# Attention pair pipeline reordered on ScalarE, VectorE and TensorE: probability transposes and their hi/lo splits moved between the score tiles

A Trainium2 kernel in raw Bass, reviewed for correctness before it was run.

## The reference

~~~python
import numpy as np
import jax
import jax.numpy as jnp
def _softmax(x, axis=-1):
    return jax.nn.softmax(x, axis=axis)
def _gelu(x):
    return jax.nn.gelu(x, approximate=True)
def _silu(x):
    return jax.nn.silu(x)
def _sigmoid(x):
    return jax.nn.sigmoid(x)
def _layernorm(x, axis=-1, eps=1e-05):
    m = jnp.mean(x, axis=axis, keepdims=True)
    v = jnp.var(x, axis=axis, keepdims=True)
    return (x - m) / jnp.sqrt(v + eps)
def _scatter_add(tgt, idx, src, axis=0):
    return tgt.at[idx].add(src)
def _segment_sum(src, seg, n):
    return jax.ops.segment_sum(src, seg, n)
kernel_name = 'mk_macaron_d1_jaxref_r8_b4170c'
def setup_inputs(seed: int=0):
    np.random.seed(seed)
    _w = jnp.asarray
    def _L0_attn_setup():
        import jax, jax.numpy as jnp
        import numpy as np
        DIM = 128
        HEADS = 16
        DIM_HEAD = 64
        INNER = HEADS * DIM_HEAD
        def _attention(x, ln_gamma, ln_beta, w_qkv, w_out, b_out):
            b, n, _ = x.shape
            scale = DIM_HEAD ** (-0.5)
            mu = jnp.mean(x, axis=-1, keepdims=True)
            var = jnp.var(x, axis=-1, keepdims=True)
            xn = (x - mu) / jnp.sqrt(var + 1e-05) * ln_gamma + ln_beta
            qkv = jnp.einsum('bnd,ed->bne', xn, w_qkv)
            q, k, v = jnp.split(qkv, 3, axis=-1)
            reshape = lambda t: t.reshape(b, n, HEADS, DIM_HEAD).transpose(0, 2, 1, 3)
            q, k, v = (reshape(q) * scale, reshape(k), reshape(v))
            sim = jnp.einsum('bhid,bhjd->bhij', q, k)
            mask_value = -jnp.finfo(sim.dtype).max
            causal = jnp.triu(jnp.ones((n, n), dtype=bool), k=1)
            sim = jnp.where(causal, mask_value, sim)
            sim = sim - jax.lax.stop_gradient(jnp.max(sim, axis=-1, keepdims=True))
            attn = jax.nn.softmax(sim, axis=-1)
            out = jnp.einsum('bhij,bhjd->bhid', attn, v)
            out = out.transpose(0, 2, 1, 3).reshape(b, n, INNER)
            return jnp.einsum('bne,de->bnd', out, w_out) + b_out
        key = jax.random.key(seed)
        ks = jax.random.split(key, 6)
        x = jax.random.normal(ks[0], (2, 256, DIM), dtype=jnp.float32)
        ln_gamma = jnp.ones((DIM,), dtype=jnp.float32)
        ln_beta = jnp.zeros((DIM,), dtype=jnp.float32)
        w_qkv = jax.random.normal(ks[1], (3 * INNER, DIM), dtype=jnp.float32) * DIM ** (-0.5)
        w_out = jax.random.normal(ks[2], (DIM, INNER), dtype=jnp.float32) * INNER ** (-0.5)
        b_out = jax.random.normal(ks[3], (DIM,), dtype=jnp.float32) * 0.02
        return {'x': x, 'ln_gamma': ln_gamma, 'ln_beta': ln_beta, 'w_qkv': w_qkv, 'w_out': w_out, 'b_out': b_out}
    _L0_attn_in = _L0_attn_setup()
    def _L0_ffn_setup():
        import jax, jax.numpy as jnp
        import numpy as np
        DIM = 128
        HIDDEN = 384
        SCALE = 1.0 / 127.0
        def _dequant(w_int, dtype):
            return w_int.astype(dtype) * jnp.asarray(SCALE, dtype)
        key = jax.random.key(seed)
        k_x, k_g, k_u, k_d = jax.random.split(key, 4)
        x = jax.random.normal(k_x, (4, 256, DIM), dtype=jnp.float32)
        w_gate = jax.random.randint(k_g, (HIDDEN, DIM), -127, 128, dtype=jnp.int32)
        w_up = jax.random.randint(k_u, (HIDDEN, DIM), -127, 128, dtype=jnp.int32)
        w_down = jax.random.randint(k_d, (DIM, HIDDEN), -127, 128, dtype=jnp.int32)
        return {'x': x, 'w_gate': w_gate, 'w_up': w_up, 'w_down': w_down}
    _L0_ffn_in = _L0_ffn_setup()
    _d = {'L0_attn_x': _L0_attn_in['x'], 'L0_attn_ln_gamma': _L0_attn_in['ln_gamma'], 'L0_attn_ln_beta': _L0_attn_in['ln_beta'], 'L0_attn_w_qkv': _L0_attn_in['w_qkv'], 'L0_attn_w_out': _L0_attn_in['w_out'], 'L0_attn_b_out': _L0_attn_in['b_out'], 'L0_ffn_w_gate': _L0_ffn_in['w_gate'], 'L0_ffn_w_up': _L0_ffn_in['w_up'], 'L0_ffn_w_down': _L0_ffn_in['w_down']}
    _x0 = _d['L0_attn_x']
    _d['L0_attn_x'] = jax.random.normal(jax.random.fold_in(jax.random.key(seed), 1), (8, 512, 128), dtype=_x0.dtype)
    del _x0
    return _d
def reference(L0_attn_x, L0_attn_ln_gamma, L0_attn_ln_beta, L0_attn_w_qkv, L0_attn_w_out, L0_attn_b_out, L0_ffn_w_gate, L0_ffn_w_up, L0_ffn_w_down):
    def _L0_attn_ref(x, ln_gamma, ln_beta, w_qkv, w_out, b_out):
        import jax, jax.numpy as jnp
        import numpy as np
        DIM = 128
        HEADS = 16
        DIM_HEAD = 64
        INNER = HEADS * DIM_HEAD
        def _attention(x, ln_gamma, ln_beta, w_qkv, w_out, b_out):
            b, n, _ = x.shape
            scale = DIM_HEAD ** (-0.5)
            mu = jnp.mean(x, axis=-1, keepdims=True)
            var = jnp.var(x, axis=-1, keepdims=True)
            xn = (x - mu) / jnp.sqrt(var + 1e-05) * ln_gamma + ln_beta
            qkv = jnp.einsum('bnd,ed->bne', xn, w_qkv)
            q, k, v = jnp.split(qkv, 3, axis=-1)
            reshape = lambda t: t.reshape(b, n, HEADS, DIM_HEAD).transpose(0, 2, 1, 3)
            q, k, v = (reshape(q) * scale, reshape(k), reshape(v))
            sim = jnp.einsum('bhid,bhjd->bhij', q, k)
            mask_value = -jnp.finfo(sim.dtype).max
            causal = jnp.triu(jnp.ones((n, n), dtype=bool), k=1)
            sim = jnp.where(causal, mask_value, sim)
            sim = sim - jax.lax.stop_gradient(jnp.max(sim, axis=-1, keepdims=True))
            attn = jax.nn.softmax(sim, axis=-1)
            out = jnp.einsum('bhij,bhjd->bhid', attn, v)
            out = out.transpose(0, 2, 1, 3).reshape(b, n, INNER)
            return jnp.einsum('bne,de->bnd', out, w_out) + b_out
        return _attention(x, ln_gamma, ln_beta, w_qkv, w_out, b_out)
    def _L0_ffn_ref(x, w_gate, w_up, w_down):
        import jax, jax.numpy as jnp
        import numpy as np
        DIM = 128
        HIDDEN = 384
        SCALE = 1.0 / 127.0
        def _dequant(w_int, dtype):
            return w_int.astype(dtype) * jnp.asarray(SCALE, dtype)
        wg = _dequant(w_gate, x.dtype)
        wu = _dequant(w_up, x.dtype)
        wd = _dequant(w_down, x.dtype)
        gate = jnp.einsum('bsd,hd->bsh', x, wg)
        up = jnp.einsum('bsd,hd->bsh', x, wu)
        h = jax.nn.silu(gate) * up
        return jnp.einsum('bsh,dh->bsd', h, wd)
    x = L0_attn_x
    x = x + 0.5 * _L0_ffn_ref(_layernorm(x, axis=-1), L0_ffn_w_gate, L0_ffn_w_up, L0_ffn_w_down)
    x = x + _L0_attn_ref(_layernorm(x, axis=-1), L0_attn_ln_gamma, L0_attn_ln_beta, L0_attn_w_qkv, L0_attn_w_out, L0_attn_b_out)
    x = x + 0.5 * _L0_ffn_ref(_layernorm(x, axis=-1), L0_ffn_w_gate, L0_ffn_w_up, L0_ffn_w_down)
    return x
_drawn_inputs = setup_inputs
def setup_inputs(seed=0):
    import zlib
    import numpy as np
    out = dict(_drawn_inputs(seed))
    spreads = {'L0_attn_ln_gamma': (1.0, 0.6), 'L0_attn_ln_beta': (0.0, 0.8)}
    factors = {'L0_attn_w_qkv': 8.0, 'L0_attn_w_out': 8.0, 'L0_attn_b_out': 200.0}
    for name, (base, spread) in spreads.items():
        noise = np.random.default_rng([zlib.crc32(name.encode()), seed]).standard_normal(out[name].shape)
        drawn = base * np.exp(spread * noise) if base else spread * noise
        out[name] = jnp.asarray(drawn.astype(out[name].dtype))
    for name, factor in factors.items():
        out[name] = (out[name] * factor).astype(out[name].dtype)
    return out
~~~

## The kernel before

This version passed the check below.

Parts that the change does not touch are left out, as marked.

~~~python
import concourse.bass as bass
from concourse import mybir
from contextlib import ExitStack
def macaron_block_kernel(nc, x, ln_gamma, ln_beta, w_qkv, w_out, b_out, w_gate, w_up, w_down, out):
    fp32, fp32r, bf16, i32 = mybir.dt.float32, mybir.dt.float32r, mybir.dt.bfloat16, mybir.dt.int32
    ALU, ACT, AX = mybir.AluOpType, mybir.ActivationFunctionType, mybir.AxisListType
    P = 128
    BATCH, SEQ, D = x.shape
    assert D == P
    QT = SEQ // P
    INNER = w_out.shape[1]
    DH = 64
    HEADS = INNER // DH
    PAIRS = HEADS // 2
    HID = w_gate.shape[0]
    HJ = HID // P
    assert HJ == 3
    SCALE_INT8 = 1.0 / 127.0
    SM_SCALE = DH ** -0.5
    EPS = 1e-5
    MASKED = -3.0e38
    WJ = 3 * HJ
    NPREP = 13
    POFF = [0, P, 3 * P, 6 * P]
    PCOLS = 10 * P
    TOFF = [0, 4 * P, 7 * P]
    TCOLS = 9 * P
    TGROUPS = [(0, 4, [(0, q) for q in range(4)]),
# ... lines 29 to 33 left out
    with ctx:
        def sb(name, shape, dt=fp32):
            return ctx.enter_context(nc.sbuf_tensor(name, shape, dt))
        def sem(name):
            return ctx.enter_context(nc.semaphore(name))
# ... lines 39 to 52 left out
        woT = sb("woT", [P, INNER])
        m_hi = sb("m_hi", [P, HEADS * P], fp32r)
        m_lo = sb("m_lo", [P, HEADS * P], fp32r)
        n_hi = sb("n_hi", [P, HEADS * P], fp32r)
        n_lo = sb("n_lo", [P, HEADS * P], fp32r)
        xres = sb("xres", [P, BATCH * QT, D])
        xa_hi = sb("xa_hi", [P, BATCH * SEQ], fp32r)
        xa_lo = sb("xa_lo", [P, BATCH * SEQ], fp32r)
        KINDS = ("ffn", "attn")
        VAR_EPS = {"ffn": (1.0, EPS), "attn": (1.0 + EPS, EPS * EPS)}
# ... lines 63 to 88 left out
        pt3 = [sb(f"pt3_{h}", [P, P]) for h in range(2)]
        negm = sb("negm", [P, 2, QT])
        rsum = sb("rsum", [P, 2, QT])
        rrec = sb("rrec", [P, 2, QT])
        prob = [wqkv_sb[:, :, :].rearrange("p r d -> p (r d)")[:, h * PCOLS:(h + 1) * PCOLS] for h in range(2)]
        pt_hi = [sb(f"pt_hi{h}", [P, TCOLS], fp32r) for h in range(2)]
        pt_lo = [sb(f"pt_lo{h}", [P, TCOLS], fp32r) for h in range(2)]
        bank = [ctx.enter_context(nc.psum_tensor(f"bank{i}", [P, SEQ], fp32)) for i in range(8)]
# ... lines 97 to 101 left out
        SBANK = {3: (b_s3, lambda h: 0), 2: (b_s2, lambda h: 0), 1: (b_s01, lambda h: 2 * P), 0: (b_s01, lambda h: h * P)}
        S_ORDER = [(0, 3), (0, 2), (0, 0), (1, 3), (1, 2), (1, 1)]
        E_ORDER = [(0, 3), (0, 2), (0, 1), (0, 0), (1, 0), (1, 3), (1, 2), (1, 1)]
        NS, NE = len(S_ORDER), len(E_ORDER)
        def s_count(n, h, q):
            return NS * n + S_ORDER.index((0, 0) if (h, q) in ((0, 1), (1, 0)) else (h, q)) + 1
        def e_count(n, h, q):
            return NE * n + E_ORDER.index((h, q)) + 1
        s_ld_ffn, s_ld_x0, s_ld_x = sem("ld_ffn"), sem("ld_x0"), sem("ld_x")
        s_ld_attn, s_ld_vec = sem("ld_attn"), sem("ld_vectors")
# ... lines 112 to 127 left out
        s_t, s_u, s_xhi, s_xlo = sem("t_done"), sem("u_done"), sem("tu_hi"), sem("tu_lo")
        s_s, s_max, s_exp, s_rc, s_nrm = sem("scores"), sem("maxima"), sem("exps"), sem("recips"), sem("probs")
        s_T, s_phi, s_plo, s_pv = sem("probsT"), sem("pt_hi"), sem("pt_lo"), sem("pv")
        s_y, s_yb, s_fin = sem("attn_yT"), sem("attn_back"), sem("attn_added")
        s_out = sem("stored")
        s_held = sem("held")
# ... lines 134 to 141 left out
        def attention_loop(eng, pair):
            pair(0, 0, 0, tail=False)
            with eng.Fori(0, BATCH - 1) as b:
                with eng.Fori(0, PAIRS // 2 - 1) as j:
                    pair(1, b, b * PAIRS + 2 * j + 1)
                    pair(0, b, b * PAIRS + 2 * j + 2)
                pair(1, b, b * PAIRS + (PAIRS - 1))
                pair(0, b + 1, b * PAIRS + PAIRS, done=b)
            with eng.Fori(0, PAIRS // 2 - 1) as j:
                pair(1, BATCH - 1, 2 * j + (1 + (BATCH - 1) * PAIRS))
                pair(0, BATCH - 1, 2 * j + (2 + (BATCH - 1) * PAIRS))
            pair(1, BATCH - 1, BATCH * PAIRS - 1, nxt=False)
        def ffn_phase(step, eng, m0, prepare):
            attn = prepare is not None
            last = BATCH - 1
            step(0, m0, prev=False, prev2=False, attn=attn)
            if attn:
                step(1, m0 + 1, prev2=False)
                step(2, m0 + 2)
            with eng.Fori(3 if attn else 1, last - 1) as c:
                step(c, c + m0, prev2=attn, attn=attn)
            step(last - 1, m0 + last - 1, nxt2=False, prev2=attn, attn=attn)
# ... lines 164 to 169 left out
        def _(sp):
# ... lines 171 to 177 left out
            def stage_m(j, n):
                if not isinstance(n, int):
                    sp.wait_ge(s_t, 2 * n)
                else:
                    sp.wait_ge(s_pl, 7)
                sp.dma_start(m_st[:, 0, :].bitcast(fp32), m_hi[:, bass.ds(j * 2 * P, 2 * P)].bitcast(fp32)).then_inc(s_mst, 16)
                sp.dma_start(m_st[:, 1, :].bitcast(fp32), m_lo[:, bass.ds(j * 2 * P, 2 * P)].bitcast(fp32)).then_inc(s_mst, 16)
            def stage_x(b):
                if not isinstance(b, int):
                    sp.wait_ge(s_u, 2 * PAIRS * b)
                else:
                    sp.wait_ge(s_xal, 1)
                sp.dma_start(xv[:, 0, :].bitcast(fp32), seq_slice(xa_hi, b).bitcast(fp32)).then_inc(s_xv, 16)
                sp.dma_start(xv[:, 1, :].bitcast(fp32), seq_slice(xa_lo, b).bitcast(fp32)).then_inc(s_xv, 16)
                if not isinstance(b, int):
                    sp.wait_ge(s_s, NS * PAIRS * b)
                else:
                    sp.wait_ge(s_up, HJ * BATCH)
                sp.dma_start(xq[0][:, :].bitcast(fp32), seq_slice(xa_hi, b).bitcast(fp32)).then_inc(s_xq, 16)
# ... lines 197 to 212 left out
        def _(pool):
# ... lines 214 to 232 left out
            def attn_lo(i):
                pool.wait_ge(s_xah, i + 1)
                pool.tensor_tensor(seq_slice(xa_lo, i), xa_f[:, :], seq_slice(xa_hi, i).bitcast(fp32),
                                   ALU.subtract).then_inc(s_xal, 1)
            def ffn_step(c, m, cur=True, nxt=True, nxt2=True, prev=True, prev2=True, attn=True):
                if nxt2:
                    pool.wait_ge(s_xn["ffn"], m + 2)
                    factors("ffn", m + 2)
                if cur and attn:
                    pool.wait_ge(s_hh, HJ * m + 2)
                    pool.tensor_tensor(h_lo[:, 1, :], h_f[:, 1, :], h_hi[:, 1, :].bitcast(fp32),
                                       ALU.subtract).then_inc(s_hl1, 1)
                if prev and attn:
                    if prev2:
                        pool.wait_ge(s_xn["attn"], c - 1)
# ... lines 248 to 254 left out
            def normalise(n, h, q):
                cols = prob[h][:, POFF[q]:POFF[q] + P * (q + 1)]
                pool.wait_ge(s_rc, e_count(n, h, q))
                pool.sem_inc(s_held, 1)
                pool.tensor_scalar(cols, cols, rrec[:, h, q:q + 1], 1.0, ALU.mult, ALU.mult).then_inc(s_nrm, 1)
            with pool.Fori(0, BATCH * PAIRS - 1) as n:
                for h, q in E_ORDER:
                    normalise(n, h, q)
            for h, q in E_ORDER[0:5]:
                normalise(BATCH * PAIRS - 1, h, q)
            factors("ffn", BATCH)
            for h, q in E_ORDER[5:]:
                normalise(BATCH * PAIRS - 1, h, q)
            pool.wait_ge(s_xn["ffn"], BATCH + 1)
            factors("ffn", BATCH + 1)
            ffn_phase(ffn_step, pool, BATCH, None)
        @block.scalar
        def _(act):
# ... lines 273 to 283 left out
            def norm(k, i, src):
                act.wait_ge(s_nmr[k], i + 1)
                for t in range(QT):
                    last = act.activation(xn[k][:, t, :], src(t), ACT.Identity, bias=nmr[k][:, t:t + 1],
                                          scale=rstd[k][:, t:t + 1])
                last.then_inc(s_xn[k], 1)
            def input_hi(m):
                act.wait_ge(s_xT, m + 1)
                act.activation(xT_hi[:, :], b_xT[:, :], ACT.Copy).then_inc(s_xh, 1)
            def attn_norm(i):
                if not isinstance(i, int) or i > 0:
                    act.wait_ge(s_xaT, i)
                norm("attn", i, tile_of(i))
# ... lines 297 to 299 left out
            def attn_y(b):
                act.wait_ge(s_pv, HEADS * (b + 1))
                act.activation(yT[:, :], b_y[:, :], ACT.Identity, bias=bout[:, :], scale=1.0).then_inc(s_y, 1)
            def load_table(func):
                act.activation(table[:, :], minus_half[:, 0:1], func)
            def ffn_step(c, m, cur=True, nxt=True, nxt2=True, prev=True, prev2=True, attn=True):
                last_phase_begins = isinstance(m, int) and m == BATCH and not attn
                def hidden(j):
                    act.wait_ge(s_gate, HJ * m + (j + 1))
                    act.activation(silu_g[:, j % 2, :], b_g[j % 2][:, :], ACT.Silu).then_inc(s_silu, 1)
                def hidden_hi(j):
                    act.wait_ge(s_h, HJ * m + (j + 1))
# ... lines 312 to 333 left out
                if nxt2:
                    norm("ffn", m + 2, tile_of(c + 2))
                if prev2:
                    attn_hi(c - 2)
            def prepare_m_wo():
                for i in range(4):
                    act.wait_ge(s_pp, i + 4)
                    act.activation(four_heads(m_hi, i), four(bank[i + 3]), ACT.Copy, scale=SM_SCALE).then_inc(s_ph, 1)
                for i in range(2):
                    act.wait_ge(s_pp, i + 8)
                    act.activation(woT[:, i * SEQ:(i + 1) * SEQ], bank[i][:, :], ACT.Copy).then_inc(s_ph, 1)
            def prepare_n():
                for i in range(4):
                    act.wait_ge(s_pp, i + 10)
                    act.activation(four_heads(n_hi, i), four(bank[i + 3]), ACT.Copy).then_inc(s_ph, 1)
            def prepare():
                prepare_m_wo()
                attn_norm(BATCH - 1)
                load_table(ACT.Exp)
                prepare_n()
                attn_hi(BATCH - 1)
            norm("ffn", 0, tile_of(0))
            act.wait_ge(s_zero, 2)
            load_table(ACT.Silu)
            input_hi(0)
            norm("ffn", 1, tile_of(1))
            ffn_phase(ffn_step, act, 0, prepare)
            def pt_split(h, k, groups):
                if groups[0] == 0 and (not isinstance(k, int) or k > 1):
                    act.wait_ge(s_pv, k - 1)
                for g in groups:
                    off, w = TGROUPS[g][0], P * TGROUPS[g][1]
                    act.wait_ge(s_T, 3 * k + (g + 1))
                    act.activation(pt_hi[h][:, off:off + w], b_t[g % 2][:, 0:w], ACT.Copy).then_inc(s_phi, 1)
            def softmax(h, n):
                for eh, q in (E_ORDER[0:5] if h == 0 else E_ORDER[5:8]):
                    if not isinstance(n, int) or n > 0:
                        if q == 3:
                            act.wait_ge(s_T, 6 * n - 3 + 3 * h)
                        if (eh, q) == (1, 0):
                            act.wait_ge(s_T, 6 * n - 2)
                    sbank, off = SBANK[q]
                    act.wait_ge(s_max, s_count(n, eh, q))
                    act.activation(prob[eh][:, POFF[q]:POFF[q] + P * (q + 1)],
                                   sbank[:, off(eh):off(eh) + P * (q + 1)],
                                   ACT.Exp, bias=negm[:, eh, q:q + 1], scale=1.0,
                                   accum_out=rsum[:, eh, q:q + 1]).then_inc(s_exp, 1)
            def scores_side(m):
                for h in range(2):
                    act.wait_ge(s_t, 2 * m + (h + 1))
                    if not isinstance(m, int) or m > 0:
                        act.wait_ge(s_s, NS * m - (3 if h == 0 else 0))
                    act.activation(t_hi[:, :, h, :], four(b_x[h]), ACT.Copy).then_inc(s_xhi, 1)
            def values_hi(buf, n, i):
                act.wait_ge(s_u, 2 * n + (i + 1))
                rows, w = (slice(0, 2), slice(2, 3))[i], (2 - i) * 2 * P
                act.activation(u_hi[buf][:, rows, :, :].rearrange("p k h d -> p (k h d)"),
                               b_x[i][:, 0:w], ACT.Copy).then_inc(s_xhi, 1)
            def pair(i, b, n, tail=True, done=None, nxt=True):
                if tail:
                    pt_split(1, 2 * n - 1, (2,))
                softmax(0, n)
                values_hi(i, n, 0)
                values_hi(i, n, 1)
                if done is not None:
                    attn_y(done)
                pt_split(0, 2 * n, (0, 1, 2))
                softmax(1, n)
                if nxt:
                    scores_side(n + 1)
                else:
                    norm("ffn", BATCH, tile_of(0))
                    load_table(ACT.Silu)
                pt_split(1, 2 * n + 1, (0, 1))
            scores_side(0)
            attention_loop(act, pair)
            input_hi(BATCH)
            pt_split(1, BATCH * HEADS - 1, (2,))
            ffn_phase(ffn_step, act, BATCH, None)
        @block.vector
        def _(dve):
            def stats_tiles(k, src):
                dve.sem_inc(s_held, 1)
                for t in range(QT):
                    last = dve.bn_stats(bnst[k][:, t, :], src(t))
                last.then_inc(s_st[k], 1)
            def stats_merge(k, i):
                dve.wait_ge(s_st[k], i + 1)
                dve.sem_inc(s_held, 1)
                for t in range(QT):
                    last = dve.bn_aggr(bnmv[k][:, t, :], bnst[k][:, t, :])
                last.then_inc(s_mv[k], 1)
            def stats_end(k, i):
                if not isinstance(i, int) or i > 0:
                    dve.wait_ge(s_nmr[k], i)
                dve.wait_ge(s_mv[k], i + 1)
                dve.tensor_scalar(negmean[k][:, :], bnmv[k][:, :, 0], -1.0, None, ALU.mult)
                dve.tensor_scalar(vareps[k][:, :], bnmv[k][:, :, 1], *VAR_EPS[k], ALU.mult, ALU.add).then_inc(s_ve[k], 1)
            def stats(k, i, src):
                stats_tiles(k, src)
                stats_merge(k, i)
                stats_end(k, i)
            def tile_of(chunk):
                return lambda t: xres[:, bass.ds(chunk * QT + t, 1), :].rearrange("p a d -> p (a d)")
            def flat(chunk):
                return tiles(chunk).rearrange("p t d -> p (t d)")
            def input_lo(m):
                dve.wait_ge(s_xh, m + 1)
                dve.tensor_tensor(xT_lo[:, :], b_xT[:, :], xT_hi[:, :].bitcast(fp32), ALU.subtract).then_inc(s_xl, 1)
            def hidden(m, j):
                dve.wait_ge(s_silu, HJ * m + (j + 1))
                dve.wait_ge(s_up, HJ * m + (j + 1))
                if j == 0 and (not isinstance(m, int) or m > 0):
                    dve.wait_ge(s_hl, 2 * m)
                if j == 2:
                    dve.wait_ge(s_hl, 2 * m + 1)
                dve.tensor_tensor(h_f[:, j % 2, :], silu_g[:, j % 2, :], b_u[j % 2][:, :], ALU.mult).then_inc(s_h, 1)
            def hidden_lo(m, j):
                dve.wait_ge(s_hh, HJ * m + (j + 1))
                dve.tensor_tensor(h_lo[:, j, :], h_f[:, j % 2, :], h_hi[:, j, :].bitcast(fp32),
                                  ALU.subtract).then_inc(s_hl1 if j == 1 else s_hl, 1)
            def attn_add(b):
                dve.wait_ge(s_yb, b + 1)
                dve.tensor_tensor(flat(b), b_t[1][:, :], flat(b), ALU.add).then_inc(s_fin, 1)
            def attn_input(i):
                if not isinstance(i, int) or i > 0:
                    dve.wait_ge(s_xal, i)
                dve.wait_ge(s_xaT, i + 1)
                dve.tensor_scalar(xa_f[:, :], b_xa[:, :], gamma[:, :], beta[:, :],
                                  ALU.mult, ALU.add).then_inc(s_xaf, 1)
            def ffn_step(c, m, cur=True, nxt=True, nxt2=True, prev=True, prev2=True, attn=True):
                last_phase_begins = isinstance(m, int) and m == BATCH and not attn
                if cur:
                    hidden(m, 0)
# ... lines 468 to 479 left out
                if prev:
                    dve.wait_ge(s_bk, m)
                    dve.scalar_tensor_tensor(flat(c - 1), b_back[:, :], 0.5, flat(c - 1),
                                             ALU.mult, ALU.add).then_inc(s_x1, 1)
                if prev and attn:
                    dve.wait_ge(s_x1, c)
                    stats_tiles("attn", tile_of(c - 1))
                if cur and not attn:
                    hidden_lo(m, 1)
                if cur:
                    hidden(m, 2)
                if nxt:
                    input_lo(m + 1)
                if prev and attn:
                    stats_merge("attn", c - 1)
                if cur:
                    hidden_lo(m, 2)
                if prev and attn:
                    stats_end("attn", c - 1)
                if prev2:
# ... lines 500 to 512 left out
            dve.wait_ge(s_ld_ffn, 48)
            dve.tensor_scalar(wffn_f[:, :], wffn_i[:, :], SCALE_INT8, None, ALU.mult).then_inc(s_wf, 1)
            for i in range(3):
                cols = slice(i * SEQ, min((i + 1) * SEQ, WJ * P))
# ... lines 517 to 524 left out
                prepare_m()
                prepare_n()
                attn_input(BATCH - 1)
            ffn_phase(ffn_step, dve, 0, prepare)
            def pt_split(h, k, groups):
                for g in groups:
                    off, w = TGROUPS[g][0], P * TGROUPS[g][1]
                    dve.wait_ge(s_phi, 3 * k + (g + 1))
                    if g == 2:
                        dve.tensor_copy(pt3[h][:, :], b_t[0][:, w:w + P])
                    dve.tensor_tensor(pt_lo[h][:, off:off + w], b_t[g % 2][:, 0:w],
                                      pt_hi[h][:, off:off + w].bitcast(fp32), ALU.subtract).then_inc(s_plo, 1)
            def maxima(h, n, q):
                dst = negm[:, :, 0] if q == 0 else negm[:, h, q:q + 1]
                src = {3: b_s3[:, :], 2: b_s2[:, 0:3 * P], 1: b_s01[:, 2 * P:],
                       0: b_s01[:, 0:2 * P].rearrange("p (h k) -> p h k", h=2)}[q]
                dve.wait_ge(s_s, s_count(n, h, q))
                last = dve.tensor_reduce(dst, src, axis=AX.X, op=ALU.max, negate=True)
                if (h, q) != (0, 1):
                    last.then_inc(s_max, 1)
            def recip(n, h, q):
                dve.wait_ge(s_exp, e_count(n, h, q))
                dve.reciprocal(rrec[:, h, q:q + 1], rsum[:, h, q:q + 1]).then_inc(s_rc, 1)
            def values_lo(buf, n, i):
                rows, w = (slice(0, 2), slice(2, 3))[i], (2 - i) * 2 * P
                dve.wait_ge(s_xhi, 4 * n + (i + 3))
                if i == 1:
                    dve.tensor_copy(u3[buf][:, :], b_x[1][:, 2 * P:])
                dve.tensor_tensor(u_lo[buf][:, rows, :, :].rearrange("p k h d -> p (k h d)"), b_x[i][:, 0:w],
                                  u_hi[buf][:, rows, :, :].rearrange("p k h d -> p (k h d)").bitcast(fp32),
                                  ALU.subtract).then_inc(s_xlo, 1)
            def softmax(h, n, tail):
                maxima(h, n, 3)
                maxima(h, n, 2)
                if tail:
                    pt_split(1 - h, 2 * n + h - 1, (1,))
                maxima(h, n, 1)
                recip(n, h, 3)
                if h == 0:
                    maxima(0, n, 0)
                if tail:
                    pt_split(1 - h, 2 * n + h - 1, (2,))
                recip(n, h, 2)
                recip(n, h, 1)
                if h == 0:
                    recip(n, 0, 0)
                    recip(n, 1, 0)
            def scores_side(m):
                for h in range(2):
                    dve.wait_ge(s_xhi, 4 * m + (h + 1))
                    dve.tensor_tensor(t_lo[:, :, h, :], four(b_x[h]), t_hi[:, :, h, :].bitcast(fp32),
                                      ALU.subtract).then_inc(s_xlo, 1)
            def pair(i, b, n, tail=True, done=None, nxt=True):
                softmax(0, n, tail)
                if not nxt:
                    dve.wait_ge(s_fin, BATCH - 1)
                    stats("ffn", BATCH, tile_of(0))
                values_lo(i, n, 0)
                values_lo(i, n, 1)
                pt_split(0, 2 * n, (0,))
                softmax(1, n, True)
                if done is not None:
                    attn_add(done)
                if nxt:
                    scores_side(n + 1)
                pt_split(1, 2 * n + 1, (0,))
            scores_side(0)
            attention_loop(dve, pair)
            pt_split(1, BATCH * HEADS - 1, (1,))
            input_lo(BATCH)
            pt_split(1, BATCH * HEADS - 1, (2,))
            stats("ffn", BATCH + 1, tile_of(1))
            ffn_phase(ffn_step, dve, BATCH, None)
        @block.tensor
        def _(pe):
            def split_product(dst, lhs, rhs, start=True, stop=True):
                pe.matmul(dst, lhs[0], rhs[1], start=start, stop=False)
                pe.matmul(dst, lhs[1], rhs[0], start=False, stop=False)
                return pe.matmul(dst, lhs[0], rhs[0], start=False, stop=stop)
            pe.wait_ge(s_ident, 2)
            pe.wait_ge(s_wf, 1)
            for i in range(3):
                for k in range(4 * i, min(4 * i + 4, WJ)):
                    last = pe.transpose(bank[i + 5][:, (k - 4 * i) * P:(k - 4 * i + 1) * P],
                                        wffn_f[:, k * P:(k + 1) * P], ident[:, :])
                last.then_inc(s_pp, 1)
            def transpose4(dst, src):
                for t in range(QT):
                    last = pe.transpose(dst[:, t * P:(t + 1) * P], src(t), ident[:, :])
                return last
            def ffn_input(m):
                pe.wait_ge(s_xn["ffn"], m + 1)
                transpose4(b_xT, lambda t: xn["ffn"][:, t, :]).then_inc(s_xT, 1)
            def ffn_w(part, j):
                cols = slice((part * HJ + j) * P, (part * HJ + j + 1) * P)
                return wffn_hi[:, cols], wffn_lo[:, cols]
            def gate_up(m, j):
                if j == 0:
                    pe.wait_ge(s_xl, m + 1)
                if j == 0 and (not isinstance(m, int) or m > 0):
                    pe.wait_ge(s_h, HJ * m)
                if j == 2:
                    pe.wait_ge(s_h, HJ * m + 1)
                split_product(b_g[j % 2][:, :], ffn_w(0, j), (xT_hi[:, :], xT_lo[:, :])).then_inc(s_gate, 1)
                split_product(b_u[j % 2][:, :], ffn_w(1, j), (xT_hi[:, :], xT_lo[:, :])).then_inc(s_up, 1)
            def down(m, j):
                if j == 1:
                    pe.wait_ge(s_hl1, m + 1)
                else:
                    pe.wait_ge(s_hl, 2 * m + (1 if j == 0 else 2))
                last = split_product(b_d[:, :], ffn_w(2, j), (h_hi[:, j, :], h_lo[:, j, :]),
                                     start=j == 0, stop=j == HJ - 1)
# ... lines 637 to 641 left out
            def attn_input(i):
                pe.wait_ge(s_xn["attn"], i + 1)
                if not isinstance(i, int) or i > 0:
                    pe.wait_ge(s_xaf, i)
                transpose4(b_xa, lambda t: xn["attn"][:, t, :]).then_inc(s_xaT, 1)
            def ffn_step(c, m, cur=True, nxt=True, nxt2=True, prev=True, prev2=True, attn=True):
                last_phase_begins = isinstance(m, int) and m == BATCH and not attn
                if cur and not last_phase_begins:
                    gate_up(m, 0)
                if prev:
# ... lines 652 to 656 left out
                if prev:
                    pe.wait_ge(s_yT, m)
                    if isinstance(m, int) and m == BATCH + 1:
                        pe.wait_ge(s_fin, BATCH)
                    transpose4(b_back, lambda t: yT[:, t * P:(t + 1) * P]).then_inc(s_bk, 1)
                if cur:
# ... lines 663 to 673 left out
            def heads_of(i):
                return [8 * (i // 2) + 2 * k + i % 2 for k in range(4)]
            def prepare_m_wo():
                pe.wait_ge(s_x1, BATCH)
                pe.wait_ge(s_ld_attn, 32)
                for i in range(4):
                    for k, head in enumerate(heads_of(i)):
                        last = pe.matmul(bank[i + 3][:, k * P:(k + 1) * P], head_rows(1, head), head_rows(0, head),
                                         start=True, stop=True)
                    last.then_inc(s_pp, 1)
                for i in range(2):
                    for k in range(4):
                        last = pe.transpose(bank[i][:, k * P:(k + 1) * P],
                                            wo_sb[:, (4 * i + k) * P:(4 * i + k + 1) * P], ident[:, :])
                    last.then_inc(s_pp, 1)
            def prepare_n():
                pe.wait_ge(s_ph, 9)
                for i in range(4):
                    pe.wait_ge(s_pl, i + 4)
                    for k, head in enumerate(heads_of(i)):
                        half = slice(DH * (head % 2), DH * (head % 2) + DH)
                        last = pe.matmul(bank[i + 3][:, k * P:(k + 1) * P], head_rows(2, head),
                                         woT[half, (head // 2) * P:(head // 2 + 1) * P], start=True, stop=True)
                    last.then_inc(s_pp, 1)
            ffn_input(0)
            pe.wait_ge(s_pl, 3)
            def prepare():
                prepare_m_wo()
                prepare_n()
                attn_input(BATCH - 1)
            ffn_phase(ffn_step, pe, 0, prepare)
            pe.wait_ge(s_pl, NPREP - 2)
            pe.wait_ge(s_mask, 3)
            pe.wait_ge(s_zero, 2)
            def transpose_probs(h, k, groups, done=None):
                for g in groups:
                    if g == 0:
                        pe.wait_ge(s_nrm, 4 * (k + 1))
                        if not isinstance(k, int) or k > 0:
                            pe.wait_ge(s_plo, 3 * k)
                    if g == 1 and done is not None:
                        pe.wait_ge(s_fin, done + 1)
                    if g == 2:
                        pe.wait_ge(s_plo, 3 * k + 1)
                    blocks = TGROUPS[g][2]
                    for i, (kt, q) in enumerate(blocks):
                        last = pe.transpose(b_t[g % 2][:, i * P:(i + 1) * P],
                                            prob[h][:, POFF[q] + kt * P:POFF[q] + (kt + 1) * P], ident[:, :])
                    last.then_inc(s_T, 1)
            def scores(h, b, n, tiles_of):
                for q in tiles_of:
                    pe.wait_ge(s_xlo, 4 * n + (h + 1 if q > 0 else 2))
                    if h == 0 and q == 3:
                        pe.wait_ge(s_xq, 32 * (b + 1))
                    if h == 1:
                        pe.wait_ge(s_exp, e_count(n, 0, q) if q > 1 else e_count(n, 1, 0))
                    elif not isinstance(n, int) or n > 0:
                        pe.wait_ge(s_exp, NE * n - (q - 1 if q > 0 else 0))
                    sbank, off = SBANK[q]
                    heads, keys = (2, 1) if q == 0 else (1, q + 1)
                    dst = sbank[:, off(h):off(h) + heads * keys * P]
                    t = [v[:, 0, :, :] if q == 0 else v[:, 0:keys, h, :] for v in (t_hi, t_lo)]
                    x = [v[:, q * P:(q + 1) * P] for v in xq]
                    split_product(dst.rearrange("p (a c) -> p a c", c=P), x, t, stop=False)
                    last = pe.matmul(dst[:, q * P:] if q > 0 else dst, ident_bf[:, :], mask_bf[:, 0:heads * P],
                                     start=False, stop=True)
                    if (h, q) != (0, 1):
                        last.then_inc(s_s, 1)
            def probs_values(h, k, buf, n, first=False, last_of_seq=False, done=None):
                pe.wait_ge(s_plo, 3 * k + 3)
                if h == 0:
                    pe.wait_ge(s_xlo, 4 * n + 4)
                if first:
                    if done is not None:
                        pe.wait_ge(s_y, done + 1)
                    pe.matmul(b_y[:, :], zero_bf[:, 0:P], zero_bf[:, :], start=True, stop=False)
                for kt in range(QT - 1):
                    split_product(b_y[:, kt * P:], (u_hi[buf][:, kt, h, :], u_lo[buf][:, kt, h, :]),
                                  [pt[h][:, TOFF[kt]:TOFF[kt] + SEQ - kt * P] for pt in (pt_hi, pt_lo)],
                                  start=False, stop=False)
                last = pe.matmul(b_y[:, (QT - 1) * P:], u3[buf][:, h * P:(h + 1) * P], pt3[h][:, :],
                                 start=False, stop=False)
                if last_of_seq:
                    last = pe.matmul(b_y[:, :], zero_bf[:, 0:P], zero_bf[:, :], start=False, stop=True)
                last.then_inc(s_pv, 1)
            def values(b, n, cols):
                pe.wait_ge(s_xv, 32 * (b + 1))
                for i in range(2):
                    pe.wait_ge(s_xlo, 4 * n + (i + 1))
                    for kt in (2 * i, 2 * i + 1):
                        rows = slice(kt * P, (kt + 1) * P)
                        last = split_product(b_x[i][:, (kt % 2) * 2 * P:(kt % 2 + 1) * 2 * P],
                                             (xv[:, 0, rows], xv[:, 1, rows]), (n_hi[:, cols], n_lo[:, cols]))
                    last.then_inc(s_u, 1)
            def scores_side(b, m):
                pe.wait_ge(s_xal, b + 1)
                pe.wait_ge(s_mst, 32 * (m + 1))
                for h in range(2):
                    if not isinstance(m, int) or m > 0:
                        pe.wait_ge(s_xlo, 4 * m - 1 + h)
                    cols = slice(h * P, (h + 1) * P)
                    split_product(b_x[h][:, :], (m_st[:, 0, cols], m_st[:, 1, cols]),
                                  (seq_slice(xa_hi, b), seq_slice(xa_lo, b))).then_inc(s_t, 1)
            def pair(i, b, n, tail=True, done=None, nxt=True):
                scores(0, b, n, (3, 2))
                if tail:
                    transpose_probs(1, 2 * n - 1, (2,))
                scores(0, b, n, (1, 0))
                values(b, n, bass.ds((n % PAIRS) * 2 * P, 2 * P))
                if tail:
                    probs_values(1, 2 * n - 1, 1 - i, n - 1, last_of_seq=done is not None)
                transpose_probs(0, 2 * n, (0, 1))
                scores(1, b, n, (3, 2))
                transpose_probs(0, 2 * n, (2,))
                scores(1, b, n, (1,))
                if done is not None:
                    pe.wait_ge(s_plo, 6 * n + 2)
                    attn_back(done)
                if nxt:
                    scores_side((n + 1) // PAIRS, n + 1)
                probs_values(0, 2 * n, i, n, first=done is not None or not tail, done=done)
                transpose_probs(1, 2 * n + 1, (0, 1), done)
            scores_side(0, 0)
            attention_loop(pe, pair)
            ffn_input(BATCH)
            k = BATCH * HEADS - 1
            transpose_probs(1, k, (2,))
            gate_up(BATCH, 0)
            probs_values(1, k, 1, BATCH * PAIRS - 1, last_of_seq=True)
            ffn_phase(ffn_step, pe, BATCH, None)
_INS = ['L0_attn_x', 'L0_attn_ln_gamma', 'L0_attn_ln_beta', 'L0_attn_w_qkv', 'L0_attn_w_out', 'L0_attn_b_out',
        'L0_ffn_w_gate', 'L0_ffn_w_up', 'L0_ffn_w_down']
def kernel(**inputs):
    import numpy as _np
    import concourse.bacc as _bacc
    from concourse import mybir as _mybir
    from concourse.bass_utils import run_bass_kernel_spmd as _run
    nc = _bacc.Bacc("TRN2", target_bir_lowering=False, num_devices=1)
    arrays, args = {}, []
    for name in _INS:
        a = _np.ascontiguousarray(inputs[name])
        arrays[f"in_{name}_dram"] = a
        args.append(nc.dram_tensor(f"in_{name}_dram", a.shape, _mybir.dt.from_np(a.dtype), kind="ExternalInput").ap())
    shape = arrays["in_L0_attn_x_dram"].shape
    args.append(nc.dram_tensor("out_0_dram", shape, _mybir.dt.float32, kind="ExternalOutput").ap())
    macaron_block_kernel(nc, *args)
    r = _run(nc, [arrays], core_ids=[0])
    return r.results[0]["out_0_dram"]
~~~

## The change

The change re-staggers the software pipeline over head pairs so that each head's probability transposes and splits run inside the next head's softmax. The first two exponentials and reciprocals of a head are issued early, and the previous head's three transpose groups are then split while the remaining score tiles are produced. TensorE interleaves score tiles and transposes to match. The bank that the attention back-transpose uses is now protected by one `s_fin` wait at the end of the pair, and the last head's splits move after the loop.

~~~diff
--- before.py
+++ after.py
@@ -364,21 +364,21 @@
                 for g in groups:
                     off, w = TGROUPS[g][0], P * TGROUPS[g][1]
                     act.wait_ge(s_T, 3 * k + (g + 1))
                     act.activation(pt_hi[h][:, off:off + w], b_t[g % 2][:, 0:w], ACT.Copy).then_inc(s_phi, 1)
-            def softmax(h, n):
-                for eh, q in (E_ORDER[0:5] if h == 0 else E_ORDER[5:8]):
+            def exponentials(n, tiles_of):
+                for h, q in tiles_of:
                     if not isinstance(n, int) or n > 0:
                         if q == 3:
                             act.wait_ge(s_T, 6 * n - 3 + 3 * h)
-                        if (eh, q) == (1, 0):
+                        if (h, q) == (1, 0):
                             act.wait_ge(s_T, 6 * n - 2)
                     sbank, off = SBANK[q]
-                    act.wait_ge(s_max, s_count(n, eh, q))
-                    act.activation(prob[eh][:, POFF[q]:POFF[q] + P * (q + 1)],
-                                   sbank[:, off(eh):off(eh) + P * (q + 1)],
-                                   ACT.Exp, bias=negm[:, eh, q:q + 1], scale=1.0,
-                                   accum_out=rsum[:, eh, q:q + 1]).then_inc(s_exp, 1)
+                    act.wait_ge(s_max, s_count(n, h, q))
+                    act.activation(prob[h][:, POFF[q]:POFF[q] + P * (q + 1)],
+                                   sbank[:, off(h):off(h) + P * (q + 1)],
+                                   ACT.Exp, bias=negm[:, h, q:q + 1], scale=1.0,
+                                   accum_out=rsum[:, h, q:q + 1]).then_inc(s_exp, 1)
             def scores_side(m):
                 for h in range(2):
                     act.wait_ge(s_t, 2 * m + (h + 1))
                     if not isinstance(m, int) or m > 0:
@@ -388,26 +388,28 @@
                 act.wait_ge(s_u, 2 * n + (i + 1))
                 rows, w = (slice(0, 2), slice(2, 3))[i], (2 - i) * 2 * P
                 act.activation(u_hi[buf][:, rows, :, :].rearrange("p k h d -> p (k h d)"),
                                b_x[i][:, 0:w], ACT.Copy).then_inc(s_xhi, 1)
+            def softmax(h, n, tail=True):
+                exponentials(n, [(h, 3), (h, 2)])
+                if tail:
+                    pt_split(1 - h, 2 * n + h - 1, (0, 1, 2))
+                exponentials(n, [(0, 1), (0, 0), (1, 0)] if h == 0 else [(1, 1)])
             def pair(i, b, n, tail=True, done=None, nxt=True):
-                if tail:
-                    pt_split(1, 2 * n - 1, (2,))
-                softmax(0, n)
+                softmax(0, n, tail)
                 values_hi(i, n, 0)
                 values_hi(i, n, 1)
                 if done is not None:
                     attn_y(done)
-                pt_split(0, 2 * n, (0, 1, 2))
                 softmax(1, n)
                 if nxt:
                     scores_side(n + 1)
                 else:
                     norm("ffn", BATCH, tile_of(0))
-                    load_table(ACT.Silu)
-                pt_split(1, 2 * n + 1, (0, 1))
             scores_side(0)
             attention_loop(act, pair)
+            load_table(ACT.Silu)
+            pt_split(1, BATCH * HEADS - 1, (0, 1))
             input_hi(BATCH)
             pt_split(1, BATCH * HEADS - 1, (2,))
             ffn_phase(ffn_step, act, BATCH, None)
         @block.vector
@@ -555,17 +557,17 @@
                                   ALU.subtract).then_inc(s_xlo, 1)
             def softmax(h, n, tail):
                 maxima(h, n, 3)
                 maxima(h, n, 2)
+                recip(n, h, 3)
+                recip(n, h, 2)
                 if tail:
-                    pt_split(1 - h, 2 * n + h - 1, (1,))
+                    pt_split(1 - h, 2 * n + h - 1, (0, 1))
                 maxima(h, n, 1)
-                recip(n, h, 3)
                 if h == 0:
                     maxima(0, n, 0)
                 if tail:
                     pt_split(1 - h, 2 * n + h - 1, (2,))
-                recip(n, h, 2)
                 recip(n, h, 1)
                 if h == 0:
                     recip(n, 0, 0)
                     recip(n, 1, 0)
@@ -580,18 +582,16 @@
                     dve.wait_ge(s_fin, BATCH - 1)
                     stats("ffn", BATCH, tile_of(0))
                 values_lo(i, n, 0)
                 values_lo(i, n, 1)
-                pt_split(0, 2 * n, (0,))
                 softmax(1, n, True)
                 if done is not None:
                     attn_add(done)
                 if nxt:
                     scores_side(n + 1)
-                pt_split(1, 2 * n + 1, (0,))
             scores_side(0)
             attention_loop(dve, pair)
-            pt_split(1, BATCH * HEADS - 1, (1,))
+            pt_split(1, BATCH * HEADS - 1, (0, 1))
             input_lo(BATCH)
             pt_split(1, BATCH * HEADS - 1, (2,))
             stats("ffn", BATCH + 1, tile_of(1))
             ffn_phase(ffn_step, dve, BATCH, None)
@@ -704,16 +704,14 @@
             ffn_phase(ffn_step, pe, 0, prepare)
             pe.wait_ge(s_pl, NPREP - 2)
             pe.wait_ge(s_mask, 3)
             pe.wait_ge(s_zero, 2)
-            def transpose_probs(h, k, groups, done=None):
+            def transpose_probs(h, k, groups):
                 for g in groups:
                     if g == 0:
                         pe.wait_ge(s_nrm, 4 * (k + 1))
                         if not isinstance(k, int) or k > 0:
                             pe.wait_ge(s_plo, 3 * k)
-                    if g == 1 and done is not None:
-                        pe.wait_ge(s_fin, done + 1)
                     if g == 2:
                         pe.wait_ge(s_plo, 3 * k + 1)
                     blocks = TGROUPS[g][2]
                     for i, (kt, q) in enumerate(blocks):
@@ -776,28 +774,32 @@
                                   (seq_slice(xa_hi, b), seq_slice(xa_lo, b))).then_inc(s_t, 1)
             def pair(i, b, n, tail=True, done=None, nxt=True):
                 scores(0, b, n, (3, 2))
                 if tail:
+                    transpose_probs(1, 2 * n - 1, (0, 1))
+                scores(0, b, n, (1, 0))
+                if tail:
                     transpose_probs(1, 2 * n - 1, (2,))
-                scores(0, b, n, (1, 0))
                 values(b, n, bass.ds((n % PAIRS) * 2 * P, 2 * P))
                 if tail:
                     probs_values(1, 2 * n - 1, 1 - i, n - 1, last_of_seq=done is not None)
+                scores(1, b, n, (3, 2))
                 transpose_probs(0, 2 * n, (0, 1))
-                scores(1, b, n, (3, 2))
+                scores(1, b, n, (1,))
                 transpose_probs(0, 2 * n, (2,))
-                scores(1, b, n, (1,))
                 if done is not None:
                     pe.wait_ge(s_plo, 6 * n + 2)
                     attn_back(done)
                 if nxt:
                     scores_side((n + 1) // PAIRS, n + 1)
                 probs_values(0, 2 * n, i, n, first=done is not None or not tail, done=done)
-                transpose_probs(1, 2 * n + 1, (0, 1), done)
+                if done is not None:
+                    pe.wait_ge(s_fin, done + 1)
             scores_side(0, 0)
             attention_loop(pe, pair)
+            k = BATCH * HEADS - 1
+            transpose_probs(1, k, (0, 1))
             ffn_input(BATCH)
-            k = BATCH * HEADS - 1
             transpose_probs(1, k, (2,))
             gate_up(BATCH, 0)
             probs_values(1, k, 1, BATCH * PAIRS - 1, last_of_seq=True)
             ffn_phase(ffn_step, pe, BATCH, None)
~~~

## The check

The check is the build for the chip, then a run in the instruction-level simulator with its race detector on. The run must end, and the outputs must be finite and agree with the reference within bounds. The ways it can end:

A. it passes
B. a data race: two accesses to the same memory (SBUF, PSUM or DRAM) that nothing orders, a PSUM bank conflict among them
C. a semaphore race: a wait that different increments can meet, or an increment or clear that is not ordered with a wait and can change what the wait sees
D. deadlock or hang: instructions wait on each other for ever, whether the build finds the cycle, the simulator stops, or the run times out
E. NaN or inf turns up in an output or on the way
F. wrong values: finite, but they differ from the reference by more than the check allows
G. a read of memory that was never written or still holds another tile's data, or an access out of bounds
H. the build refuses the kernel: no space, an operand or instruction that the hardware rules do not allow, or a check of the builder such as low-precision accumulation
I. the chip stops the program with an error

## The review, before the run

Write k = 2n+h for a head. Only the order of ScalarE, VectorE and TensorE work changes. SP and Pool are untouched.

**Counter order.**
- Exponentials now come out as (0,3),(0,2),(0,1),(0,0),(1,0),(1,3),(1,2),(1,1), which is exactly `E_ORDER`.
- Reciprocals follow the same order, so `e_count` is right for `s_exp`, `s_rc` and Pool's `s_nrm`.
- Scores and maxima keep `S_ORDER`. `maxima(0, n, 1)` still has no increment, and the next one, `maxima(0, n, 0)`, covers it.
- `s_T`, `s_phi` and `s_plo` still rise by three per head in group order. `s_xhi` and `s_xlo` keep their sequence.

**Deadlock, steady pair n.**
- TensorE issues scores (0,3),(0,2) on `s_exp` 8n-2 and 8n-1, both from pair n-1.
- T(2n-1, g0) needs `s_nrm` 8n, from the last reciprocal of pair n-1. It also needs `s_plo` 6n-3, from the last split of head 2n-2. VectorE finishes both before pair n.
- ScalarE does two exponentials, then splits g0 and g1. VectorE follows with two reciprocals and the low parts of g0 and g1.
- Scores (0,1),(0,0) need `s_exp` 8n, already past. T(2n-1, g2) needs `s_plo` 6n-2, which VectorE gives before it blocks in `maxima(h, n, 1)`.
- ScalarE's g2 split needs `s_T` 6n. Only then does it wait for the (0,0) maximum, which VectorE reaches without needing g2.
- The second half has the same shape: T(2n, g0) needs `s_nrm` 8n+4 and `s_plo` 6n, and g2 needs 6n+1. `scores_side(n + 1)` needs `s_xlo` 4n+3 and 4n+4, and these come before `softmax(1, ...)`. No cycle appears.

**Pair 0 and last pair.**
- Pair 0 skips the tail; head 0 has no `s_pv` or `s_plo` wait.
- Head 1 now runs inside a `Fori`, so its `s_pv` wait is `k - 1` = 0. That is met at once, and `pt_hi[1]` has no earlier user.
- After the loop, ScalarE runs norm, table load, g0/g1, `input_hi`, g2. TensorE runs g0/g1, `ffn_input`, g2, `gate_up`. Both are the old sequences.

**Banks `b_t`.**
- g0 waits `s_plo` 3k, so both banks are free of head k-1. g1 follows g0 directly on TensorE. g2 reuses `b_t[0]` only after `s_plo` 3k+1.

**`b_t[1]` and the back-transpose.** This place deserves the least trust.
- `pe.wait_ge(s_plo, 6 * n + 2)` frees the bank before `attn_back(done)`.
- VectorE's `attn_add(done)` reads it and raises `s_fin`.
- `pe.wait_ge(s_fin, done + 1)` now closes the pair, before the next T(2n+1, g1).
- `attn_add` precedes VectorE's `scores_side` and depends on nothing after `attn_back`, so that wait can be met.

**Score banks.**
- `b_s3` and `b_s2` are rewritten after the exponential that read them. `b_s01` is rewritten for (1,1) after `s_exp` 8n+5 and for the next pair after 8n+8. VectorE's maxima always precede ScalarE's reads, so no bank is shared at one time.

**`prob`, `rsum`, `rrec`.**
- exp(n,0,3) waits `s_T` 6n-3 and exp(n,1,3) waits 6n.
- exp(n,1,0) waits 6n-2, which suffices because q=0 has only a kt=0 block, in g0.
- Each implies the old normalisation and reciprocal are finished.

**Other buffers.**
- `pt_hi[h]` is rewritten after `s_pv` k-1, meaning head k-2 is consumed. `pt_lo` and `pt3` follow through `s_phi`.
- `u_hi[buf]` and `u3[buf]` of pair n-2 were last read before `values(n)` in TensorE order.
- `b_y` is restarted only after `s_y`.
- `t_hi`, `xq`, `xv` and `m_st` keep their waits, and the relative order of scores, values and `scores_side` is unchanged.

**Numerics and build.** Shapes, dtypes, start/stop flags and arithmetic are identical. The zero region that the Trainium skill's PSUM page describes is per bank, so moving transposes between score tiles cannot disturb `b_y`. No caller shown still passes the removed `done` argument to `transpose_probs`.

Chances: A 92%, B 3%, C 0.5%, D 2.5%, E 0.3%, F 0.8%, G 0.3%, H 0.5%, I 0.1%.
Forecast: A

## The result

The version passed the check.

## Which parts matter

Each of these was run through the same check:

- the change without its part at lines 708 to 715 (from `def transpose_probs(h, k, groups, done=None):`) of the kernel before: passed the check

## Why

The change passed. It moves existing steps on ScalarE, VectorE and TensorE and keeps almost every wait value. Write k = 2n+h for a head.

**Counted order.** Pool waits `pool.wait_ge(s_rc, e_count(n, h, q))`, which is right only if reciprocals run in `E_ORDER`. VectorE now issues (0,3),(0,2), then (0,1),(0,0),(1,0), and later (1,3),(1,2),(1,1). That is the list. Exponentials keep the same order. With the (h,2) and (h,3) reciprocals swapped, Pool would use `rrec` for tile 3 when only tile 2 had been computed.

**No cycle around group 2.** On TensorE, `transpose_probs(1, 2 * n - 1, (2,))` follows scores (0,1),(0,0) and precedes scores (1,1). ScalarE splits that group before exponentials (0,1),(0,0),(1,0). Scores (0,1),(0,0) need `s_exp` 8n and `s_xlo` up to 4n+2, all from the pair before, and group 2 itself needs `s_plo` 6n-2, from VectorE's group 0 split, so the group comes out. Had it been placed behind scores (1,1), with the rest as it is, TensorE would stop before reaching it: the `probs_values` call for head 2n-1 waits for `s_plo` 6n, which VectorE raises with the split of that group. That would be a deadlock (not run).

**Banks `b_t`.** Group 0 waits `pe.wait_ge(s_plo, 3 * k)`, so the head before has been split. Group 2 reuses `b_t[0]` after `pe.wait_ge(s_plo, 3 * k + 1)`. VectorE raises that count straight after its group 0 split.

**Back-transpose.** `pe.wait_ge(s_plo, 6 * n + 2)` comes before `attn_back(done)`. VectorE now splits groups 0 and 1 of head 2n inside `softmax(1, n, True)`, ahead of `attn_add(done)`. Had the splits of groups 1 and 2 been placed behind `attn_add`, TensorE would wait for `s_plo` before `attn_back`, while VectorE waited in `attn_add` for `s_yb`, which from its name and count comes from `attn_back`; that body is left out above (not run).

**The `s_fin` wait.** `pe.wait_ge(s_fin, done + 1)` at the end of the pair keeps the next group 1 off `b_t[1]` until `attn_add` has read it. Above `attn_back` it would block TensorE on its own later work (not run). At its present place it may be redundant. The next pair opens with `scores(0, b, n, (3, 2))`, which needs an `s_xlo` that VectorE raises in `scores_side(n + 1)`, after `attn_add` in program order. No run removes this wait.

**Reuse of `prob` and `pt_hi`.** Exponential (h,3) waits `act.wait_ge(s_T, 6 * n - 3 + 3 * h)`, all three groups of head k-2. Exponential (1,0) follows, as it did before the change, ScalarE's own group 2 split, which needs `s_T` 6n, more than the 6n-2 it asks for. `pt_hi[h]` is rewritten only after `act.wait_ge(s_pv, k - 1)`, so head k-2 has been used.

**First and last pair.** Head 0 skips the `s_pv` wait and the group 0 `s_plo` wait because k is the integer 0; its group 2 still waits for `s_plo` 1. Head 1 is split in a loop trip, and its `s_pv` wait is for 0. After the loop, all three engines issue the same tail sequence as before.

**What the run with a part left out says.** It kept the old `transpose_probs` signature and its `if g == 1 and done is not None:` branch. No new call passes `done`, so the branch never emits a wait. That run shows the part is cleanup. It says nothing about any wait in force.

**Not settled.** The bank assignments and the body of `attn_back` are left out above, and no run tests any single wait or position.

## On a chip

The simulator does not show real timing: the Trainium skill's PSUM page says that two engines on one bank and quadrant at once end the run with an error status and mostly spoil the data, so a chip run still has to bear out the ordering around `b_t` and the score banks. No chip run is shown, and no run shows whether the new order is faster.

## The review in hindsight

The forecast was right. The deciding step was the walk through a steady pair with real counts: group 2 needs `s_plo` 6n-2, "which VectorE gives before it blocks in `maxima(h, n, 1)`", and ScalarE's group 2 split needs only `s_T` 6n. That ruled out the cycle a reordering could most easily make.

Three points were loose. The review says of `s_nrm` 8n and `s_plo` 6n-3 that "VectorE finishes both before pair n". That holds for the last reciprocal and the last split, but Pool raises `s_nrm`, after its own wait on `s_rc`, and may do so later. The conclusion stands because Pool's `normalise` waits for nothing beyond the reciprocal. The review also says that head 0 has no `s_plo` wait, but group 2 of that head waits for `s_plo` 1.

It also gave the least trust to the moved `s_fin` wait without noticing the second guard. In the next pair, `pe.wait_ge(s_xlo, 4 * n + (h + 1 if q > 0 else 2))` already follows `attn_add` through VectorE's program order. The line on the removed `done` argument agrees with the run that left that part out.

## What to carry to other kernels

When a software pipeline is re-staggered across engines, check first that each counted semaphore is still raised in the order its index function assumes, then walk one steady trip and both ends with numbers. For each moved wait, find what raises it, and confirm that this increment depends on nothing the waiting engine issues later. When a run with a part left out passes, check whether that part emitted any instruction before reading the pass as evidence about ordering.
